# A change to a kernel

A Trainium2 kernel in Tile for eight cores. Each change is traced through the code before it is run; then its result is given, and at the end why.

## The reference

~~~python
import numpy as np
import jax
import jax.numpy as jnp
def _softmax(x, axis=-1):
    return jax.nn.softmax(x, axis=axis)
def _gelu(x):
    return jax.nn.gelu(x, approximate=True)
def _silu(x):
    return jax.nn.silu(x)
def _sigmoid(x):
    return jax.nn.sigmoid(x)
def _layernorm(x, axis=-1, eps=1e-05):
    m = jnp.mean(x, axis=axis, keepdims=True)
    v = jnp.var(x, axis=axis, keepdims=True)
    return (x - m) / jnp.sqrt(v + eps)
def _scatter_add(tgt, idx, src, axis=0):
    return tgt.at[idx].add(src)
def _segment_sum(src, seg, n):
    return jax.ops.segment_sum(src, seg, n)
kernel_name = 'mk_audio_tower_d1_tok_aud1d512_r4_9e9fda'
def setup_float32(seed: int=0):
    np.random.seed(seed)
    _w = jnp.asarray
    def _rec_inputs():
        import jax
        import jax.numpy as jnp
        _rk = jax.random.key(0)
        x = -0.00238186 + 1.00146 * jax.random.normal(jax.random.fold_in(_rk, 1), (64, 5000), jnp.float32)
        return x
    x = _rec_inputs()
    def _L0_tok_setup():
        import jax, jax.numpy as jnp
        import numpy as np
        B, E, G, P = (8, 16, 5000, 128)
        MASK_DENSITY = 0.1
        key = jax.random.key(0)
        k_x, k_w, k_m = jax.random.split(key, 3)
        x = jax.random.normal(k_x, (B, G), dtype=jnp.float32)
        weight = jax.random.normal(k_w, (E, G, P), dtype=jnp.float32) * 0.01
        bias = jnp.zeros((E, P), dtype=jnp.float32)
        mask = (jax.random.uniform(k_m, (G, P)) < MASK_DENSITY).astype(jnp.float32)
        return {'x': x, 'weight': weight, 'bias': bias, 'mask': mask}
    _L0_tok_all = _L0_tok_setup()
    _L0_tok_in = {k: v for k, v in _L0_tok_all.items() if k in ('weight', 'bias', 'mask')}
    del _L0_tok_all
    def _L0_attn_setup():
        import jax, jax.numpy as jnp
        import numpy as np
        EPS = 1e-12
        key = jax.random.key(0)
        x = jax.random.normal(key, (8, 512, 128), dtype=jnp.float32)
        return {'x': x}
    _L0_attn_all = _L0_attn_setup()
    _L0_attn_in = {k: v for k, v in _L0_attn_all.items() if k in ()}
    del _L0_attn_all
    def _L0_ffn_setup():
        import jax, jax.numpy as jnp
        import numpy as np
        B, S, D, F, E, NS, K = (2, 512, 128, 512, 8, 2, 2)
        key = jax.random.key(0)
        ks = jax.random.split(key, 6)
        scale = 0.02
        def p(k, shape):
            return jax.random.normal(k, shape, jnp.float32) * scale
        return {'x': jax.random.normal(ks[0], (B, S, D), jnp.float32), 'gate_w': p(ks[1], (E, D)), 'gate_b': jnp.zeros((E,), jnp.float32), 'sw1': p(ks[2], (NS, F, D)), 'sb1': jnp.zeros((NS, F), jnp.float32), 'sw2': p(ks[3], (NS, D, F)), 'sb2': jnp.zeros((NS, D), jnp.float32), 'rw1': p(ks[4], (E, F, D)), 'rb1': jnp.zeros((E, F), jnp.float32), 'rw2': p(ks[5], (E, D, F)), 'rb2': jnp.zeros((E, D), jnp.float32)}
    _L0_ffn_all = _L0_ffn_setup()
    _L0_ffn_in = {k: v for k, v in _L0_ffn_all.items() if k in ('gate_w', 'gate_b', 'sw1', 'sb1', 'sw2', 'sb2', 'rw1', 'rb1', 'rw2', 'rb2')}
    del _L0_ffn_all
    return {'x': x, 'L0_tok_weight': _L0_tok_in['weight'], 'L0_tok_bias': _L0_tok_in['bias'], 'L0_tok_mask': _L0_tok_in['mask'], 'L0_ffn_gate_w': _L0_ffn_in['gate_w'], 'L0_ffn_gate_b': _L0_ffn_in['gate_b'], 'L0_ffn_sw1': _L0_ffn_in['sw1'], 'L0_ffn_sb1': _L0_ffn_in['sb1'], 'L0_ffn_sw2': _L0_ffn_in['sw2'], 'L0_ffn_sb2': _L0_ffn_in['sb2'], 'L0_ffn_rw1': _L0_ffn_in['rw1'], 'L0_ffn_rb1': _L0_ffn_in['rb1'], 'L0_ffn_rw2': _L0_ffn_in['rw2'], 'L0_ffn_rb2': _L0_ffn_in['rb2']}
def reference_float32(x, L0_tok_weight, L0_tok_bias, L0_tok_mask, L0_ffn_gate_w, L0_ffn_gate_b, L0_ffn_sw1, L0_ffn_sb1, L0_ffn_sw2, L0_ffn_sb2, L0_ffn_rw1, L0_ffn_rb1, L0_ffn_rw2, L0_ffn_rb2):
    import jax
    import jax.numpy as jnp
    def _L0_tok_ref(x, weight, bias, mask):
        import jax, jax.numpy as jnp
        import numpy as np
        B, E, G, P = (8, 16, 5000, 128)
        MASK_DENSITY = 0.1
        W = weight * mask[None, :, :]
        out = jnp.einsum('bg,egp->bep', x, W)
        return out + bias[None, :, :]
    def _L0_attn_ref(x):
        import jax, jax.numpy as jnp
        import numpy as np
        EPS = 1e-12
        xn = x / (jnp.linalg.norm(x, axis=-1, keepdims=True) + EPS)
        scores = jnp.einsum('bid,bjd->bij', xn, xn)
        scores = scores * scores
        weights = jax.nn.softmax(scores, axis=-1)
        context = jnp.einsum('bij,bjd->bid', weights, x)
        return context
    def _L0_ffn_ref(x, gate_w, gate_b, sw1, sb1, sw2, sb2, rw1, rb1, rw2, rb2):
        import jax, jax.numpy as jnp
        import numpy as np
        B, S, D, F, E, NS, K = (2, 512, 128, 512, 8, 2, 2)
        b, s, d = x.shape
        t = x.reshape(-1, d)
        T = t.shape[0]
        hs = jax.nn.gelu(jnp.einsum('td,nfd->ntf', t, sw1) + sb1[:, None, :], approximate=False)
        shared = jnp.einsum('ntf,ndf->td', hs, sw2) + sb2.sum(axis=0)
        logits = t @ gate_w.T + gate_b
        probs = jax.nn.softmax(logits, axis=-1)
        top_v, top_i = jax.lax.top_k(probs, K)
        cw = jnp.zeros_like(probs).at[jnp.arange(T)[:, None], top_i].add(top_v)
        hr = jax.nn.gelu(jnp.einsum('td,efd->etf', t, rw1) + rb1[:, None, :], approximate=False)
        oe = jnp.einsum('etf,edf->etd', hr, rw2) + rb2[:, None, :]
        routed = jnp.einsum('etd,te->td', oe, cw)
        return (shared + routed).reshape(b, s, d)
    h = _L0_tok_ref(x, L0_tok_weight, L0_tok_bias, L0_tok_mask)
    h = h + _L0_attn_ref(_layernorm(h, axis=-1))
    h = h + _L0_ffn_ref(_layernorm(h, axis=-1), L0_ffn_gate_w, L0_ffn_gate_b, L0_ffn_sw1, L0_ffn_sb1, L0_ffn_sw2, L0_ffn_sb2, L0_ffn_rw1, L0_ffn_rb1, L0_ffn_rw2, L0_ffn_rb2)
    return h
_drawn_inputs = setup_float32
def setup_float32(seed=0):
    import zlib
    import numpy as np
    out = dict(_drawn_inputs(seed))
    spreads = {'L0_tok_bias': (0.0, 0.1),
     'L0_ffn_gate_b': (0.0, 0.1),
     'L0_ffn_sb1': (0.0, 0.1),
     'L0_ffn_sb2': (0.0, 0.1),
     'L0_ffn_rb1': (0.0, 0.668),
     'L0_ffn_rb2': (0.0, 0.1)}
    factors = {}
    for name, (base, spread) in spreads.items():
        noise = np.random.default_rng([zlib.crc32(name.encode()), seed]).standard_normal(out[name].shape)
        drawn = base * np.exp(spread * noise) if base else spread * noise
        out[name] = jnp.asarray(drawn.astype(out[name].dtype))
    for name, factor in factors.items():
        out[name] = (out[name] * factor).astype(out[name].dtype)
    return out
def setup_inputs():
    return {k: jnp.asarray(v).astype(jnp.bfloat16) for k, v in setup_float32(0).items()}
def reference(**inputs):
    out = reference_float32(**{k: v.astype(jnp.float32) for k, v in inputs.items()})
    return jax.tree.map(lambda v: v.astype(jnp.bfloat16), out)
~~~

## The kernel

This version passes the check below.

~~~python
import ml_dtypes
import numpy as np
from concourse import bass, mybir
from concourse.masks import make_identity
from concourse.libnrt import PhysicalAddress, get_dma_mask_from_physical, logical_to_physical_core_id
BF = mybir.dt.bfloat16
F32 = mybir.dt.float32
U32 = mybir.dt.uint32
ALU = mybir.AluOpType
ACTF = mybir.ActivationFunctionType
ENG = mybir.EngineType
AX = mybir.AxisListType
GROUPS = [list(range(8))]
NG = 625
PG, JG = 125, 5
PM = 112
BIG = 1e30
SUBS = tuple((e, 1) for e in range(16))
NP = 2
FIN = ((0, 2, 128), (2, 4, 128), (6, 2, 128))
FSEM = (0, 1, NP + 3)
ORDER = {
    13: ((13, (0, 1, 2)),),
    14: ((14, (0, 1, 2)), (13, (3, 4)), (14, (3, 4))),
}
def input_shard_spec():
    g = ("core_a", "core_b", "hbm")
    q = ("core_b", "hbm")
    return {
        "x": (None, g),
        "L0_tok_weight": (None, g, None),
        "L0_tok_mask": (g, None),
        "L0_ffn_rw1": ("core_a", q, None),
        "L0_ffn_rw2": ("core_a", None, q),
        "L0_ffn_sw1": ("core_a", q, None),
        "L0_ffn_sw2": ("core_a", None, q),
        "L0_ffn_rb1": ("core_a", q),
        "L0_ffn_sb1": ("core_a", q),
    }
def _consts():
    a = np.zeros((128, 319), np.float32)
    p = np.arange(128)[:, None]
    q = np.arange(32)[None, :]
    a[:, 0:32] = np.where((p % 32) // 16 == q // 16, 0.0, BIG)
    a[:, 32:160] = np.eye(128) - 1.0 / 128
    b = a[:, 160:]
    for h in range(2):
        for r in range(8):
            for i in range(8):
                b[h * 64 + r * 8 + i, 15 + 2 * h + 16 * i] = 1.0
                b[h * 64 + r * 8 + i, 143 + 2 * i + h] = 1.0
    return a.astype(ml_dtypes.bfloat16)
def kernel(tc, ins, outs):
    nc = tc.nc
    out = outs[0]
    x_d, w_d, m_d = ins["x"], ins["L0_tok_weight"], ins["L0_tok_mask"]
    ca_d = nc.inline_tensor(_consts(), name="kconst")
    with (
        tc.sbuf_pool(name="sb", bufs=1) as sb,
        tc.psum_pool(name="ps", bufs=1) as ps,
        tc.manual_schedule(engines={ENG.PE, ENG.Activation, ENG.DVE, ENG.SP, ENG.Pool}),
    ):
        def st(shape, dt, name):
            return sb.tile(shape, dt, name=name)
        def pt(shape, dt, name, tag):
            return ps.tile(shape, dt, name=name, tag=tag, bufs=1)
        ca = st([128, 319], BF, "ca")
        cb = ca[:, 160:319]
        cc_ = st([16, 128], BF, "cc_")
        idt = st([128, 128], BF, "idt")
        ident = idt[:]
        bigm = ca[:, 0:32]
        cent = ca[:, 32:160]
        x_s = st([64, NG], BF, "x_s")
        mask = st([PG, JG * 128], BF, "mask")
        wt = st([PG, 16, JG * 128], BF, "wt")
        wm = [st([PG, n, JG * 128], BF, f"wm{i}") for i, (_, n) in enumerate(SUBS)]
        part = [st([64, 256], BF, f"part{i}") for i in range(8)]
        got = [st([128, 256], BF, f"got{i}") for i in range(4)]
        fin = [st([q, n * 64 // q, 2, 128], BF, f"fin{r}") for r, n, q in FIN]
        zer = st([128, 512], BF, "zer")
        perm = st([128, 128], F32, "perm")
        xT = st([PG, JG, 64], BF, "xT")
        w1n = st([128, 5, 128], BF, "w1n")
        w2n = st([64, 5, 2, 128], BF, "w2n")
        w1c = st([128, 5, 128], BF, "w1c")
        w2a = st([128, 2, 128], BF, "w2a")
        w1a = st([128, 2, 128], BF, "w1a")
        wsh2 = st([128, 1, 2, 128], BF, "wsh2")
        wsh34 = st([128, 2, 2, 128], BF, "wsh34")
        wall = [st([128, 8, 2, 128], BF, f"wall{k}") for k in range(5)]
        tokb = st([16, 128], BF, "tokb")
        b2s = st([128, 128], BF, "b2s")
        gw = st([8, 128], BF, "gw")
        gwc = st([8, 128], BF, "gwc")
        gb = st([8, 1], BF, "gb")
        gwT = st([128, 8], BF, "gwT")
        wT = st([128, 32], BF, "wT")
        tT = st([128, 128], BF, "tT")
        t = st([128, 128], BF, "t")
        eps = st([128, 1], F32, "eps")
        iota = st([128, 8], F32, "iota")
        cwe = st([128, 32], BF, "cwe")
        cT = st([128, 128], BF, "cT")
        nc.vector.memset(zer[:], 0.0)
        make_identity(nc, idt[:])
        nc.vector.memset(eps[:], 1e-5)
        for f in fin:
            nc.vector.memset(f[:], 0.0)
        junk = st([128, 1], F32, "junk")
        nc.scalar.activation(junk[:], eps[:], ACTF.Sqrt)
        wt1 = pt([128, 512], F32, "wps", "W")
        def warm(wps, n, cols=512):
            for _ in range(n):
                nc.tensor.matmul(wps[:, 0:cols], zer[:, 0:128], zer[:, 0:cols], start=True, stop=True)
        with tc.collective(
            replica_groups=GROUPS,
            shared_outs=[g[:] for g in got] + [w[:] for w in wall + fin],
            sems=NP + 5,
        ) as cc:
            nc.sync.dma_start(out=mask[0:PM, :], in_=m_d[0 : PM * JG, :].rearrange("(p j) d -> p (j d)", j=JG))
            nc.scalar.dma_start(out=x_s[:], in_=x_d[:, :])
            nc.sync.dma_start(
                out=wt[PM:PG, :, :], in_=w_d[:, PM * JG : NG, :].rearrange("e (p j) d -> p e (j d)", j=JG)
            )
            nc.scalar.dma_start(
                out=mask[PM:PG, :], in_=m_d[PM * JG : NG, :].rearrange("(p j) d -> p (j d)", j=JG)
            )
            for e0, n in SUBS:
                for c0, c1 in ((0, 384), (384, 640)) if e0 >= 14 else ((0, 640),):
                    nc.sync.dma_start(
                        out=wt[0:PM, e0 : e0 + n, c0:c1],
                        in_=w_d[e0 : e0 + n, 0 : PM * JG, :].rearrange("e (p j) d -> p e (j d)", j=JG)[:, :, c0:c1],
                    )
            nc.sync.dma_start(out=ca[:], in_=ca_d[:, :])
            rw1, sw1 = ins["L0_ffn_rw1"], ins["L0_ffn_sw1"]
            rw2, sw2 = [ins[f"L0_ffn_{n}"].rearrange("e (p h) f -> p e h f", h=2) for n in ("rw2", "sw2")]
            nc.sync.dma_start(out=w1n[:, 0:2, :], in_=rw1[0:2].rearrange("e f d -> f e d"))
            nc.sync.dma_start(out=w2n[:, 0:2, :, :], in_=rw2[:, 0:2])
            nc.sync.dma_start(out=w1n[:, 2:4, :], in_=rw1[2:4].rearrange("e f d -> f e d"))
            nc.sync.dma_start(out=w1n[:, 4:5, :], in_=sw1.rearrange("e f d -> f e d"))
            nc.sync.dma_start(out=w2n[:, 2:4, :, :], in_=rw2[:, 2:4])
            nc.sync.dma_start(out=w2n[:, 4:5, :, :], in_=sw2)
            nc.gpsimd.dma_start(out=tokb[:], in_=ins["L0_tok_bias"][:, :])
            nc.gpsimd.dma_start(out=gw[:], in_=ins["L0_ffn_gate_w"][:, :])
            nc.gpsimd.dma_start(out=gb[:], in_=ins["L0_ffn_gate_b"][:].rearrange("(e a) -> e a", a=1))
            rb1 = ins["L0_ffn_rb1"].rearrange("(a e) f -> a e f", a=1)
            nc.gpsimd.dma_start(out=w1a[127:128, :, :], in_=rb1[:, 0:2, :])
            for w, k in ((wsh2, 2), (wsh34, 3)):
                nc.gpsimd.dma_start(out=w[127:128, 0:1, 0, :], in_=rb1[:, k : k + 1, :])
            nc.gpsimd.dma_start(
                out=wsh34[127:128, 1:2, 0, :], in_=ins["L0_ffn_sb1"].rearrange("(a e) f -> a e f", a=1)
            )
            nc.gpsimd.memset(tT[:], 1.0)
            nc.gpsimd.tensor_copy(
                cc_[:].rearrange("e (b c) -> e b c", c=16), idt[0:16, 0:16].unsqueeze(1).to_broadcast([16, 8, 16])
            )
            nc.gpsimd.tensor_copy(
                perm[:].rearrange("k (h i) -> k h i", h=2), idt[:].rearrange("k (i h) -> k h i", h=2)
            )
            nc.gpsimd.memset(cwe[:], 0.0)
            nc.gpsimd.memset(cT[:], 0.0)
            nc.gpsimd.memset(cwe[:, 8:10], 1.0)
            nc.gpsimd.memset(b2s[:], 0.0)
            b2dma = []
            for g in range(4):
                b2dma.append(
                    nc.sync.dma_start(out=b2s[32 * g : 32 * g + 8, :], in_=ins["L0_ffn_rb2"][:, :])
                )
                b2dma.append(
                    nc.sync.dma_start(out=b2s[32 * g + 8 : 32 * g + 10, :], in_=ins["L0_ffn_sb2"][:, :])
                )
            nc.gpsimd.iota(
                iota[:], pattern=[[1, 8]], base=0, channel_multiplier=0, allow_small_or_imprecise_dtypes=True
            )
            warm(wt1, 7)
            xps = pt([PG, JG, 64], BF, "xps", "A2")
            for j in range(JG):
                nc.tensor.transpose(xps[:, j, :], x_s[:, j : NG : JG], idt[0:64, 0:64])
            nc.scalar.copy(xT[:], xps[:])
            warm(wt1, 4)
            incs = {}
            pos = []
            for i, (e0, n) in enumerate(SUBS):
                for c0, c1 in ((0, 384), (384, 640)) if e0 >= 13 else ((0, 640),):
                    (nc.gpsimd if (e0, c0) == (13, 384) else nc.vector).tensor_tensor(
                        out=wm[i][:, :, c0:c1],
                        in0=wt[:, e0 : e0 + n, c0:c1],
                        in1=mask[:, c0:c1].unsqueeze(1).to_broadcast([PG, n, c1 - c0]),
                        op=ALU.mult,
                    )
                if e0 == 6:
                    h_ps = pt([128, 128], F32, "h_ps", "B")
                    hT_ps = pt([128, 128], F32, "hT_ps", "W")
                    nc.tensor.matmul(h_ps[:], cc_[:], tokb[:], start=True, stop=False)
                    nc.tensor.matmul(hT_ps[:], tokb[:], cc_[:], start=True, stop=True)
                pos.append(pt([64, n * 128], F32, f"po{i}", f"A{i % 3}"))
                for i2, js in ORDER.get(e0, ((i, range(JG)),)):
                    for j in js:
                        nc.tensor.matmul(
                            pos[i2][:], xT[:, j, :], wm[i2][:, :, j * 128 : (j + 1) * 128],
                            start=(j == 0), stop=(j == JG - 1),
                        )
                    if JG - 1 in js:
                        nc.scalar.copy(part[i2 // 2][:, (i2 % 2) * 128 : (i2 % 2) * 128 + 128], pos[i2][:])
                for q in {9: (4, 0, 1, 2, 3), 14: (5, 6), 15: (7,)}.get(e0, ()):
                    gq, hq = q // 2, q % 2
                    incs[q] = cc.remote_dma_broadcast_einops(
                        got[gq][64 * hq : 64 * hq + 64, :], part[q][:],
                        remote_sem=cc.sems[gq // 3], local_sem=cc.sems[NP + 4],
                        rearrange="R (S b) f -> S (R b) f", sizes=dict(S=8, b=8),
                    )
            hT_v = hT_ps[:].rearrange("d (b e) -> d b e", e=16)
            def consume(i):
                if i == 1:
                    cc.wait_inc(cc.sems[0], sum(incs[j] for j in range(6)), acquire=[g[:] for g in got[0:3]])
                elif i == 3:
                    cc.wait_inc(cc.sems[1], incs[6] + incs[7], acquire=[got[3][:]])
                es = [(4 * i + k, got[i][:, k * 128 : (k + 1) * 128]) for k in range(2)]
                for e, g in es:
                    nc.tensor.matmul(h_ps[:], cb[:, 15 - e : 143 - e], g, start=False, stop=(e == 13))
                for e, g in es:
                    nc.tensor.matmul(
                        hT_v[:, :, e : e + 3 : 2], g, cb[:, 143:159].rearrange("p (b h) -> p b h", h=2),
                        start=False, stop=True, skip_group_check=True,
                    )
            nc.vector.tensor_scalar(
                out=gwc[:], in0=gw[:], scalar1=gw[:, 127:128], scalar2=0.5, op0=ALU.subtract, op1=ALU.mult
            )
            nc.vector.tensor_scalar(out=gwc[:, 127:128], in0=gb[:], scalar1=0.5, scalar2=None, op0=ALU.mult)
            consume(1)
            consume(0)
            consume(2)
            for k in range(2):
                nc.vector.tensor_scalar(
                    out=w1c[:, k, :], in0=w1n[:, k, :], scalar1=w1n[:, k, 127:128], scalar2=None, op0=ALU.subtract
                )
            wp1 = pt([128, 2, 128], BF, "wp1", "A1")
            for k in range(2):
                nc.tensor.transpose(wp1[:, k, :], w1c[:, k, :], ident)
            wp2 = pt([128, 2, 128], BF, "wp2", "A2")
            for k in range(2):
                for hf in range(2):
                    nc.tensor.transpose(wp2[:, k, 64 * hf : 64 * hf + 64], w2n[:, k, hf, :], idt[0:64, 0:64])
            def perm2(ap):
                return ap.rearrange("f e (p h) -> f e h p", h=2)
            def unperm2(ap):
                return ap.rearrange("f e (h p) -> f e h p", h=2)
            nc.vector.tensor_copy(w1a[0:127, :, :], wp1[0:127, :, :])
            def share(k, src):
                incs[10 + k] = cc.remote_dma_broadcast_einops(
                    wall[k][:].rearrange("p r a d -> p r (a d)"), src.rearrange("p a d -> p (a d)"),
                    remote_sem=cc.sems[NP + max(k - 2, 0)], local_sem=cc.sems[NP + 4], repeat="R p f -> S p R f",
                )
            def center(k):
                nc.gpsimd.tensor_scalar(
                    out=w1c[:, k, :], in0=w1n[:, k, :], scalar1=w1n[:, k, 127:128], scalar2=None, op0=ALU.subtract
                )
            center(2)
            center(3)
            consume(3)
            gp = pt([128, 8], BF, "gp", "A0")
            nc.tensor.transpose(gp[:], gwc[:], idt[0:8, 0:8])
            bs1 = st([128, 6], F32, "bs1")
            mv1 = st([128, 2], F32, "mv1")
            hT = st([128, 128], BF, "hT")
            nc.scalar.copy(perm2(w2a[:]), unperm2(wp2[:]))
            nc.scalar.copy(hT[:], hT_ps[:])
            share(0, w2a[:])
            share(1, w1a[:])
            center(4)
            nc.vector.bn_stats(out=bs1[:], in_=h_ps[:])
            nc.vector.bn_aggr(out=mv1[:], in_=bs1[:])
            h = st([128, 128], F32, "h")
            nc.scalar.copy(h[:], h_ps[:])
            pq = st([128, 2], F32, "pq")
            nc.scalar.activation(pq[:, 0:1], mv1[:, 1:2], ACTF.Sqrt, bias=1e-5)
            nc.scalar.activation(pq[:, 1:2], mv1[:, 1:2], ACTF.Sqrt, scale=128.0)
            hm = st([128, 128], F32, "hm")
            nc.gpsimd.tensor_scalar(
                out=hm[:], in0=h[:], scalar1=mv1[:, 0:1], scalar2=None, op0=ALU.subtract
            )
            nc.scalar.activation(junk[:], eps[:], ACTF.Exp)
            wt2 = pt([128, 512], F32, "wt2", "W")
            hC_ps = pt([128, 128], F32, "hC_ps", "A1")
            nc.tensor.matmul(hC_ps[:], cent, hT[:], start=True, stop=True)
            warm(wt2, 2)
            hC = st([128, 128], BF, "hC")
            nc.vector.tensor_copy(hC[:], hC_ps[:])
            G = pt([128, 32], F32, "G", "A2")
            for g in range(4):
                sl = slice(32 * g, 32 * g + 32)
                nc.tensor.matmul(G[sl, :], hC[:, sl], hC[:, sl], start=True, stop=True, tile_position=(0, 32 * g))
            wpa = pt([128, 3, 128], BF, "wpa", "A0")
            wpb = pt([128, 3, 128], BF, "wpb", "B")
            for k in range(3):
                for hf in range(2):
                    nc.tensor.transpose(
                        wpb[:, k, 64 * hf : 64 * hf + 64], w2n[:, k + 2, hf, :], idt[0:64, 0:64]
                    )
            for k in range(3):
                nc.tensor.transpose(wpa[:, k, :], w1c[:, k + 2, :], ident)
            warm(wt2, 1)
            nc.scalar.copy(perm2(wsh2[:, :, 1, :]), unperm2(wpb[:, 0:1, :]))
            nc.vector.scalar_tensor_tensor(
                out=pq[:, 1:2], in0=pq[:, 0:1], scalar=1e-12, in1=pq[:, 1:2], op0=ALU.mult, op1=ALU.add
            )
            nc.vector.tensor_copy(gwT[:], gp[:])
            rq = st([128, 2], F32, "rq")
            nc.vector.reciprocal(out=rq[:], in_=pq[:])
            rrow = st([128, 32], F32, "rrow")
            nc.vector.transpose(out=rrow[:], in_=rq[:, 1:2].to_broadcast([128, 32]))
            P = st([128, 32], F32, "P")
            nc.vector.scalar_tensor_tensor(
                out=P[:], in0=G[:], scalar=rq[:, 1:2], in1=rrow[:], op0=ALU.mult, op1=ALU.mult
            )
            S = st([128, 32], F32, "S")
            nc.vector.scalar_tensor_tensor(
                out=S[:], in0=P[:], scalar=-1.0, in1=P[:], op0=ALU.mult, op1=ALU.mult
            )
            nc.tensor.matmul(wt2[0:32, 0:32], S[:], S[:], start=True, stop=True)
            warm(wt2, 1)
            warm(wt2, 1, 256)
            ns = st([128, 32], F32, "ns")
            nmx = st([128, 1], F32, "nmx")
            nc.vector.tensor_tensor_reduce(
                out=ns[:], in0=bigm, in1=S[:], scale=1.0, scalar=3e38, op0=ALU.add, op1=ALU.min,
                accum_out=nmx[:],
            )
            ew = st([128, 32], BF, "ew")
            rs = st([128, 1], F32, "rs")
            nc.scalar.activation(ew[:], ns[:], ACTF.Exp, bias=nmx[:], scale=-1.0)
            xl = st([128, 128], BF, "xl")
            nc.vector.tensor_scalar(
                out=xl[:], in0=hm[:], scalar1=rq[:, 0:1], scalar2=None, op0=ALU.mult
            )
            nc.vector.tensor_copy(wsh34[0:127, :, 0, :], wpa[0:127, 1:3, :])
            nc.vector.transpose(out=wT[:], in_=ew[:])
            nc.vector.reduce_sum(out=rs[:], in_=ew[:], axis=AX.X)
            nc.vector.tensor_copy(wsh2[0:127, 0, 0, :], wpa[0:127, 0, :])
            rr = st([128, 1], F32, "rr")
            hce = st([128, 129], F32, "hce")
            hc = hce[:, 0:128]
            nc.vector.tensor_scalar(
                out=hce[:, 128:129], in0=rs[:], scalar1=float(np.sqrt(128e-5)), scalar2=None, op0=ALU.mult
            )
            c_ps = pt([128, 128], F32, "c_ps", "A1")
            for g in range(4):
                sl = slice(32 * g, 32 * g + 32)
                nc.tensor.matmul(
                    c_ps[sl, :], wT[sl, :], xl[sl, :], start=True, stop=True, tile_position=(32 * g, 32 * g)
                )
            warm(wt2, 2)
            share(2, wsh2[:, 0, :, :])
            nc.vector.scalar_tensor_tensor(
                out=hc, in0=hm[:], scalar=rs[:], in1=c_ps[:], op0=ALU.mult, op1=ALU.add
            )
            sq = st([128, 129], F32, "sq")
            ssq = st([128, 1], F32, "ssq")
            nc.vector.tensor_tensor_reduce(
                out=sq[:], in0=hce[:], in1=hce[:], scale=1.0, scalar=0.0, op0=ALU.mult, op1=ALU.add,
                accum_out=ssq[:],
            )
            warm(wt2, 3)
            nc.vector.tensor_copy(perm2(wsh34[:, :, 1, :]), unperm2(wpb[:, 1:3, :]))
            for k in range(3, 5):
                share(k, wsh34[:, k - 3, :, :])
            sd = st([128, 1], F32, "sd")
            nc.scalar.activation(sd[:], ssq[:], ACTF.Sqrt, scale=1.0 / 128)
            r2 = st([128, 1], F32, "r2")
            nc.vector.reciprocal(out=r2[:], in_=sd[:])
            nc.vector.reciprocal(out=rr[:], in_=rs[:])
            nc.vector.tensor_scalar(out=t[:], in0=hc, scalar1=r2[:], scalar2=None, op0=ALU.mult)
            h2 = st([128, 128], F32, "h2")
            nc.vector.scalar_tensor_tensor(
                out=h2[:], in0=c_ps[:], scalar=rr[:], in1=h[:], op0=ALU.mult, op1=ALU.add
            )
            tT_ps = pt([128, 128], BF, "tT_ps", "W")
            nc.tensor.transpose(tT_ps[:], t[:], ident)
            oh = pt([128, 128], F32, "oh", "A2")
            nc.tensor.matmul(oh[:], perm[:], h2[:], start=True, stop=True)
            nc.vector.tensor_copy(
                tT[0:127, :].rearrange("d (h p) -> d h p", h=2),
                tT_ps[0:127, :].rearrange("d (p h) -> d h p", h=2),
            )
            lg_ps = pt([128, 8], F32, "lg_ps", "B")
            top = st([128, 8], F32, "top")
            idx = st([128, 8], U32, "idx")
            idf = st([128, 2], F32, "idf")
            th = st([128, 8], F32, "th")
            sel0 = st([128, 8], F32, "sel0")
            sel1 = st([128, 8], F32, "sel1")
            d1 = st([128, 8], F32, "d1")
            pe = st([128, 8], F32, "pe")
            se = st([128, 1], F32, "se")
            cw = st([128, 8], F32, "cw")
            def gate_a():
                nc.vector.max(out=top[:], in_=lg_ps[:])
            def gate_b():
                nc.vector.tensor_scalar(out=d1[:], in0=th[:], scalar1=1.0, scalar2=None, op0=ALU.add)
                nc.vector.max_index(out=idx[:], in_max=top[:], in_values=lg_ps[:])
                nc.vector.tensor_copy(idf[:], idx[:, 0:2])
                nc.vector.tensor_scalar(
                    out=sel0[:], in0=iota[:], scalar1=idf[:, 0:1], scalar2=None, op0=ALU.is_equal
                )
                nc.vector.tensor_scalar(
                    out=sel1[:], in0=iota[:], scalar1=idf[:, 1:2], scalar2=None, op0=ALU.is_equal
                )
                nc.vector.reciprocal(out=d1[:], in_=d1[:])
                nc.vector.tensor_tensor(out=sel0[:], in0=sel0[:], in1=sel1[:], op=ALU.add)
                nc.vector.tensor_scalar(
                    out=pe[:], in0=d1[:], scalar1=-0.5, scalar2=None, op0=ALU.add, op1=ALU.add, accum_out=se[:]
                )
                nc.vector.reciprocal(out=se[:], in_=se[:])
                for dst in (cwe[:, 0:8], cw[:]):
                    nc.vector.scalar_tensor_tensor(
                        out=dst, in0=pe[:], scalar=se[:], in1=sel0[:], op0=ALU.mult, op1=ALU.mult
                    )
            acc = [st([128, 128], F32, f"acc{a}") for a in range(2)]
            accb = [st([128, 128], BF, f"accb{a}") for a in range(2)]
            res = st([128, 128], BF, "res")
            hgs = {}
            def W1(k, r):
                return wall[1][:, r, k, :] if k < 2 else wall[k][:, r, 0, :]
            def W2(k, r):
                return wall[0][:, r, k, :] if k < 2 else wall[k][:, r, 1, :]
            def mm1(k):
                if k == 0:
                    cc.wait_inc(cc.sems[NP], sum(incs[10 + j] for j in range(3)), acquire=[w[:] for w in wall[0:3]])
                if k > 2:
                    cc.wait_inc(cc.sems[NP + k - 2], incs[10 + k], acquire=[wall[k][:]])
                cuts = {0: (0, 2, 8), 3: (0, 4, 8), 4: (0, 5, 7, 8)}.get(k, (0, 8))
                if k == 0:
                    hps = [pt([128, 2, 128], F32, "hp00", "W"), pt([128, 6, 128], F32, "hp01", "A0")]
                else:
                    hps = [pt([128, 8, 128], F32, f"hp{k}", f"A{k % 3}")]
                def hp(r0, r1):
                    if k == 0 and r0 >= 2:
                        return hps[1][:, r0 - 2 : r1 - 2, :]
                    return hps[0][:, r0:r1, :]
                for r in range(8):
                    if (k, r) == (0, 2):
                        nc.tensor.matmul(lg_ps[:], tT[:], gwT[:], start=True, stop=True)
                        gate_a()
                    nc.tensor.matmul(hp(r, r + 1)[:, 0, :], W1(k, r), tT[:], start=True, stop=True)
                for r0, r1 in zip(cuts, cuts[1:]):
                    hg = st([128, r1 - r0, 128], BF, f"hg{k}{r0}")
                    nc.scalar.activation(hg[:], hp(r0, r1), ACTF.Gelu)
                    for r in range(r0, r1):
                        hgs[k, r] = hg[:, r - r0, :]
                    if (k, r0) == (0, 0):
                        nc.scalar.activation(th[:], lg_ps[:], ACTF.Tanh, bias=top[:, 0:1], scale=-1.0)
            os_ = {}
            def mm2(k, pe_only=False, dve_only=False):
                if k < 4:
                    if not dve_only:
                        if k >= 2:
                            os_[k] = [
                                pt([128, 128], F32, f"o{k}{a}", tag)[:]
                                for a, tag in enumerate(("B", "A2") if k == 2 else ("W", "A0"))
                            ]
                        else:
                            o = pt([128, 2, 128], F32, f"o{k}", "BW"[k % 2])
                            os_[k] = [o[:, a, :] for a in range(2)]
                        for a in range(2):
                            for c in range(4):
                                nc.tensor.matmul(
                                    os_[k][a], hgs[k, 4 * a + c], W2(k, 4 * a + c),
                                    start=(c == 0), stop=(c == 3),
                                )
                    if pe_only:
                        return
                    o = os_[k]
                    for a in range(2):
                        e = 4 * a + k
                        if (k, a) == (0, 1):
                            nc.vector.tensor_scalar(
                                out=acc[1][:], in0=o[a], scalar1=cw[:, e : e + 1], scalar2=None, op0=ALU.mult
                            )
                        else:
                            dst = accb[a] if k == 3 else acc[a]
                            nc.vector.scalar_tensor_tensor(
                                out=dst[:], in0=o[a], scalar=cw[:, e : e + 1], in1=acc[a][:],
                                op0=ALU.mult, op1=ALU.add,
                            )
                    if k == 3:
                        nc.vector.tensor_tensor(out=accb[0][:], in0=accb[0][:], in1=accb[1][:], op=ALU.add)
                else:
                    for r in range(8):
                        nc.tensor.matmul(osh[:], hgs[k, r], W2(k, r), start=False, stop=(r == 7))
                    nc.vector.tensor_tensor(out=res[:], in0=osh[:], in1=accb[0][:], op=ALU.add)
            mm1(0)
            nc.vector.tensor_copy(acc[0][:], oh[:])
            mm1(1)
            mm1(2)
            gate_b()
            for g in range(4):
                sl = slice(32 * g, 32 * g + 32)
                nc.vector.transpose(out=cT[sl, sl], in_=cwe[sl, :])
            mm2(0, pe_only=True)
            mm1(3)
            mm2(0, dve_only=True)
            mm2(1)
            mm1(4)
            mm2(2)
            mm2(3)
            osh = pt([128, 128], F32, "osh", "B")
            nc.tensor.matmul(osh[:], cT[:], b2s[:], start=True, stop=False)
            mm2(4)
            cc.wait_inc(
                cc.sems[NP + 4], len(incs) * nc.gpsimd.remote_dma_broadcast_local_sem_inc,
                acquire_for_writing=[p[:] for p in part] + [w2a[:], w1a[:], wsh2[:], wsh34[:]],
                block_collective=True,
            )
            for arm in tc.SwitchCoreId([ENG.Pool], n=256):
                rank = arm.logical % 8
                node = arm.node_id_4
                if True:
                    dst = PhysicalAddress.from_phys(
                        logical_to_physical_core_id(arm.logical - rank, node), node_id=node
                    )
                    mask_ = get_dma_mask_from_physical(arm.pa.phys, dst.phys)
                    fi = [i for i, (r, n, q) in enumerate(FIN) if r <= rank < r + n][0]
                    p0 = 64 * (rank - FIN[fi][0]) % FIN[fi][2]
                    slot = 64 * (rank - FIN[fi][0]) // FIN[fi][2]
                    pieces = [
                        (
                            [bass.Src(res[64 * hf : 64 * hf + 64, :])],
                            [
                                bass.Dst(
                                    fin[fi][p0 : p0 + 64, slot, hf, :],
                                    rid=dst.rid, pnc=dst.pnc, write_sem=cc.sems[FSEM[fi]].sem,
                                )
                            ],
                        )
                        for hf in range(2)
                    ]
                    cc.remote_dma_fused([bass.RemoteDMATransfer(dma_engine_mask=mask_, pieces=pieces)])
                if not rank:
                    for i, (r0, n, _) in enumerate(FIN):
                        tot = 0
                        for r in range(r0, r0 + n):
                            src = logical_to_physical_core_id(arm.logical + r, node)
                            tot += bin(get_dma_mask_from_physical(src, arm.pa.phys)).count("1")
                        cc.wait_inc(cc.sems[FSEM[i]], tot, acquire=[fin[i][:]])
        o_v = out[:, :, :].flatten()
        for f, (r, n, q) in zip(fin, FIN):
            o_dma = nc.sync.dma_start(
                out=o_v[r * 16384 : (r + n) * 16384].rearrange("(s q f) -> q s f", q=q, f=256),
                in_=f[:].rearrange("q s h d -> q s (h d)"),
            )
            if not r:
                for d in b2dma[0:3]:
                    tc.add_manual_dep(o_dma.ins, d.ins.name, mybir.DependencyInfo(mybir.DependencyClass.Sync, mybir.DependencyReason.DATA), reason="b2s loaded")
~~~

## The check

Each version is built for the chip and then run in the instruction-level simulator with its race detector on. The run must end, and the outputs must be finite and agree with the reference within bounds. A version can fail by a data race, a semaphore race, a deadlock, NaN or inf, wrong values, a read of memory that it has not written, or a refusal by the build. The simulator fills memory that was never written with NaN and refuses most reads of bytes that still belong to an earlier tile. Tile gives a tile its slot at its first write; tiles of one tag take their slots in the order in which the code first writes them, while other ready work may be reordered; a deadlock over slots is found when the kernel is built. The race detector takes semaphore waits and drains, with what follows from them, as order. Queue order serves between TensorE's matmuls and transposes, except in the row-tile case below; on another engine it does not order a compute instruction's write after an earlier compute instruction's read, whatever the distance. It also counts as data races, when nothing orders them, two engines on one PSUM bank and 32-partition quadrant, reads included; two matmuls from different row tiles of one tiling mode into one bank and quadrant; and two Pool instructions in which different Q7 cores both read or both write the same 16 partitions, the cores being counted from each operand's start partition. A wait on an engine's compute instruction covers its earlier compute instructions. Most reads of SBUF or PSUM bytes last written under another tensor's name are refused, padding included.

## Change 1, to the kernel above

~~~diff
--- before.py
+++ after.py
@@ -141,7 +141,6 @@
             nc.sync.dma_start(out=w1n[:, 4:5, :], in_=sw1.rearrange("e f d -> f e d"))
             nc.sync.dma_start(out=w2n[:, 2:4, :, :], in_=rw2[:, 2:4])
             nc.sync.dma_start(out=w2n[:, 4:5, :, :], in_=sw2)
-            nc.gpsimd.dma_start(out=tokb[:], in_=ins["L0_tok_bias"][:, :])
             nc.gpsimd.dma_start(out=gw[:], in_=ins["L0_ffn_gate_w"][:, :])
             nc.gpsimd.dma_start(out=gb[:], in_=ins["L0_ffn_gate_b"][:].rearrange("(e a) -> e a", a=1))
             rb1 = ins["L0_ffn_rb1"].rearrange("(a e) f -> a e f", a=1)
@@ -179,11 +178,18 @@
                 nc.tensor.transpose(xps[:, j, :], x_s[:, j : NG : JG], idt[0:64, 0:64])
             nc.scalar.copy(xT[:], xps[:])
             warm(wt1, 4)
+            def after(later, earlier):
+                tc.add_manual_dep(
+                    later.ins,
+                    earlier.ins.name,
+                    mybir.DependencyInfo(mybir.DependencyClass.Sync, mybir.DependencyReason.DATA),
+                    reason="issue order",
+                )
             incs = {}
             pos = []
             for i, (e0, n) in enumerate(SUBS):
                 for c0, c1 in ((0, 384), (384, 640)) if e0 >= 13 else ((0, 640),):
-                    (nc.gpsimd if (e0, c0) == (13, 384) else nc.vector).tensor_tensor(
+                    prod = (nc.gpsimd if (e0, c0) == (13, 384) else nc.vector).tensor_tensor(
                         out=wm[i][:, :, c0:c1],
                         in0=wt[:, e0 : e0 + n, c0:c1],
                         in1=mask[:, c0:c1].unsqueeze(1).to_broadcast([PG, n, c1 - c0]),
@@ -192,8 +198,6 @@
                 if e0 == 6:
                     h_ps = pt([128, 128], F32, "h_ps", "B")
                     hT_ps = pt([128, 128], F32, "hT_ps", "W")
-                    nc.tensor.matmul(h_ps[:], cc_[:], tokb[:], start=True, stop=False)
-                    nc.tensor.matmul(hT_ps[:], tokb[:], cc_[:], start=True, stop=True)
                 pos.append(pt([64, n * 128], F32, f"po{i}", f"A{i % 3}"))
                 for i2, js in ORDER.get(e0, ((i, range(JG)),)):
                     for j in js:
@@ -203,6 +207,8 @@
                         )
                     if JG - 1 in js:
                         nc.scalar.copy(part[i2 // 2][:, (i2 % 2) * 128 : (i2 % 2) * 128 + 128], pos[i2][:])
+                if e0 == 9:
+                    after(nc.gpsimd.dma_start(out=tokb[:], in_=ins["L0_tok_bias"][:, :]), prod)
                 for q in {9: (4, 0, 1, 2, 3), 14: (5, 6), 15: (7,)}.get(e0, ()):
                     gq, hq = q // 2, q % 2
                     incs[q] = cc.remote_dma_broadcast_einops(
@@ -218,11 +224,11 @@
                     cc.wait_inc(cc.sems[1], incs[6] + incs[7], acquire=[got[3][:]])
                 es = [(4 * i + k, got[i][:, k * 128 : (k + 1) * 128]) for k in range(2)]
                 for e, g in es:
-                    nc.tensor.matmul(h_ps[:], cb[:, 15 - e : 143 - e], g, start=False, stop=(e == 13))
+                    nc.tensor.matmul(h_ps[:], cb[:, 15 - e : 143 - e], g, start=(e == 4), stop=(e == 13))
                 for e, g in es:
                     nc.tensor.matmul(
                         hT_v[:, :, e : e + 3 : 2], g, cb[:, 143:159].rearrange("p (b h) -> p b h", h=2),
-                        start=False, stop=True, skip_group_check=True,
+                        start=(e == 4), stop=False, skip_group_check=True,
                     )
             nc.vector.tensor_scalar(
                 out=gwc[:], in0=gw[:], scalar1=gw[:, 127:128], scalar2=0.5, op0=ALU.subtract, op1=ALU.mult
@@ -258,7 +264,9 @@
                 )
             center(2)
             center(3)
+            nc.tensor.matmul(h_ps[:], cc_[:], tokb[:], start=False, stop=False)
             consume(3)
+            nc.tensor.matmul(hT_ps[:], tokb[:], cc_[:], start=False, stop=True, skip_group_check=True)
             gp = pt([128, 8], BF, "gp", "A0")
             nc.tensor.transpose(gp[:], gwc[:], idt[0:8, 0:8])
             bs1 = st([128, 6], F32, "bs1")
@@ -551,4 +559,4 @@
             )
             if not r:
                 for d in b2dma[0:3]:
-                    tc.add_manual_dep(o_dma.ins, d.ins.name, mybir.DependencyInfo(mybir.DependencyClass.Sync, mybir.DependencyReason.DATA), reason="b2s loaded")
+                    after(o_dma, d)
~~~

### Trace

1. The diff, hunk by hunk.
- Hunk 1 removes the early Pool-queue load of `tokb` ([16,128] bf16).
- Hunk 2 adds a helper `after` (a Sync dependency) and binds the product instruction to `prod`.
- Hunk 3 removes the two bias matmuls at `e0 == 6` (into `h_ps`, tag B, and `hT_ps`, tag W).
- Hunk 4 adds the `tokb` load at `e0 == 9`, tied to `prod`, before the five broadcasts.
- Hunk 5 changes flags in `consume`: `start=(e == 4)` for both targets, and `stop=False` for `hT_v`.
- Hunk 6 adds the h bias matmul before `consume(3)` and the hT bias matmul after it.
- Hunk 7 replaces the output's manual dependency call with `after(o_dma, d)`.

2. Hunks 1 and 4: who writes `tokb` before it is read? The only writer is `nc.gpsimd.dma_start(out=tokb[:], ...)`, now recorded in the trip `e0 == 9`. The only readers are `cc_[:], tokb[:]` and `tokb[:], cc_[:]`, both recorded after `consume(2)`. The writer precedes both in program text, so Tile records read-after-write edges and TensorE waits on the DMA's full count. `cc_` is written by Pool before the loop, unchanged. No other instruction touches `tokb`, and its name gives it its own slot with bufs=1. This closes.

3. Hunk 2: what is `prod` when used? For e0 = 0 to 12 the range tuple has one entry, so `prod` is that trip's only product. At e0 = 9, `(e0, c0)` is (9, 0), which is not (13, 384), so `prod` is the VectorE product writing `wm[9]`. Later rebinding at 13, 14 and 15 happens after the call. The dependency object is the one the old output line used, with `.ins` and `.ins.name`.

4. Can the added wait form a cycle? Pool's order in this region is the setup memsets and copies, iota, the `tokb` DMA (waiting on product 9), the broadcasts of parts 4, 0, 1, 2, 3, then the Pool product for e0 = 13.
- Product 9 on VectorE needs `wt[:, 9:10]`, loaded on the SP queue, and `mask`, loaded on the SP and ACT queues.
- VectorE's earlier instructions are memsets and products 0 to 8, none of which needs Pool work after iota.
- The identity and `cc_` that PE needs come earlier.
- The next Pool instruction after the load sends `part[4]`, whose second half is the copy of `pos[9]`, which already needs product 9. The Pool queue is therefore held by nothing it would not soon have waited for.
- The Pool product at 13 comes after both, as before.

There is no cycle.

5. Does the moved load disturb the Pool DMA count? There were seven plain Pool DMAs (`tokb`, `gw`, `gb`, `w1a`, `wsh2`, `wsh34`, `sb1`), and there are still seven, with `tokb` last. Their waits are Tile's own. The broadcasts keep `cc.sems`, and `len(incs)` stays 8 + 5 = 13, so the final local wait has the same count.

6. Hunk 3: pool slots. Tag W was `wt1`, `hT_ps`, `wt2`, and so on; tag B was `h_ps`, `wpb`, `lg_ps`, and so on. First writes of `hT_ps` and `h_ps` move to `consume(1)`, still after the last `warm(wt1, 4)`. They also stay before `wt2` and `wpb`, which are first written after the copies of hT and h are recorded. `hT_v` is only a view, made before any write. The order within each tag is unchanged. The po tiles use A0 to A2 and are not involved.

7. Hunk 5, `h_ps`. The calls are `consume(1)`, `consume(0)`, `consume(2)`, `consume(3)`, with e = 4i + k, so e runs 4, 5, 0, 1, 8, 9, 12, 13. The first is e = 4, with weights `cb[:, 11:139]` (128 columns) and `got[1][:, 0:128]`. Its output is all [128,128] with start=True, so every element is overwritten. The rest accumulate. Bias enters between 9 and 12 with start=False and stop=False, and e = 13 carries the stop. The sum is the old one in another order, in fp32.

8. Hunk 5, `hT_ps`: is start on a partial write sound? At e = 4 the output is `hT_v[:, :, 4:7:2]`, which is columns 4 and 6 of each of 8 blocks, 16 columns in all. By the Trainium skill's PSUM page, a start clears the written-bits of the whole 2 KiB bank over the written quadrants (here all four) and overwrites the addressed columns. A strided output sets bits only on its own columns.
- e = 5 then goes to columns 5, 7; e = 0 to 0, 2; e = 1 to 1, 3.
- e = 8 goes to 8, 10; e = 9 to 9, 11; e = 12 to 12, 14; e = 13 to 13, 15.

Each meets clear bits and overwrites, and the eight sets cover 0 to 15 exactly once. No later start hits this bank before the copy: `wp1`, `wp2` and `gp` are in A1, A2 and A0, while `wt2` comes after the copy. Stale `wps` data is never added, because its bits are cleared at e = 4.

9. Is the bias into hT complete? It comes after `consume(3)`, so all 128 columns have been written and their bits are set. `tokb[:], cc_[:]` with start=False adds bias to every element. Had it stood before `consume(3)`, columns 12 to 15 would have been overwritten by bias and then accumulated onto, which gives the same sum. Both orders hold. `nc.scalar.copy(hT[:], hT_ps[:])` is recorded afterwards.

10. Group checks on hT. Every hT matmul, the bias included, has `skip_group_check=True`. The last one has `stop=True`, and the Trainium skill's PSUM page says the stop flag has no effect on hardware. `h_ps` is an ordinary group of one start and one stop on one region, so its bias without the skip sits inside an open group. Whether a start=False write to clear-bit columns counts as a read of old bytes is settled by the simulator following the written-bits: it overwrites.

11. Row tiles: do K = 16 bias matmuls next to K = 128 ones conflict? The bias operands start at partition 0, and so do the `got` and `cb` operands. They are not two different row tiles of one tiling mode, since one kind spans the full array. The Trainium skill's TensorE page says matmuls start and complete in program order, so writes into the bank land in order. Operand start partitions and dtypes (bf16 with bf16) are legal, and the PSUM output is fp32.

12. PSUM bank users. `h_ps` is read by `bn_stats` and `scalar.copy`, both recorded after e = 13. `hT_ps` is read by one ACT copy after the bias. Between `consume(1)` and those reads only TensorE touches banks B and W. VectorE's and ACT's other PSUM reads (`wp1`, `wp2`) lie in A1 and A2. No cross-engine overlap appears.

13. Hunk 7. `after(o_dma, d)` issues the same call for `b2dma[0:3]`; only the reason text differs. The helper was defined earlier in the same function, so the name resolves after the collective block.

14. Weighing. The riskiest new access is the first hT matmul that starts a bank while writing only 16 of 128 columns, followed by start=False writes elsewhere. It is closed by `start=(e == 4)` clearing the full bank, by disjoint covering columns, and by the bias coming last. The added Pool wait is implied by the broadcast that follows. No fault remains; some uncertainty is left in the treatment of the partial group. The forecast is a pass.

Verdict before the run: it passes the check (chance of passing: 88 in 100).

### Result

The version passed the check.

## Why change 1 passed

A near version gave wrong values:

~~~text
AssertionError: relative error 1.811857e-01 > 2e-2
assert 0.18118573582481062 < 0.02
~~~

From that version to this one:

~~~diff
--- before.py
+++ after.py
@@ -229,5 +229,5 @@
                     nc.tensor.matmul(
                         hT_v[:, :, e : e + 3 : 2], g, cb[:, 143:159].rearrange("p (b h) -> p b h", h=2),
-                        start=True, stop=(i == 3), skip_group_check=True,
+                        start=(e == 4), stop=False, skip_group_check=True,
                     )
             nc.vector.tensor_scalar(
~~~

The place most easily broken is `hT_ps`, whose accumulation is now opened by a matmul that writes only part of the bank. The deciding rule is on the Trainium skill's PSUM page: a start clears the written-bits of the whole 2 KiB bank over the written quadrants and leaves the data. A later matmul without start adds where a bit is set and overwrites where it is clear.

With `start=(e == 4)` the bank is cleared once. The calls e = 4, 5, 0, 1, 8, 9, 12, 13 each set 16 fresh columns, together all 128. The last matmul, `nc.tensor.matmul(hT_ps[:], tokb[:], cc_[:], start=False, ...)`, then finds every bit set and adds the bias.

In the near version `start=True` stood on every call. Each call cleared the bits of the earlier ones, though their data stayed. After e = 13 only columns 13 and 15 of each 16-column block had bits, so the bias matmul overwrote 14 of every 16 columns, 112 of 128, with bias alone. `hT` and the attention scores built from it were wrong. That accounts for `relative error 1.811857e-01 > 2e-2`, with no error raised earlier. The `stop` argument differs too, but by the page it does nothing on hardware.

In the kernel before change 1 the bias matmul came first, with `start=True`, and all later ones had `start=False`.

The trace in hindsight. The forecast was right. Step 8 decided it, with step 9: one start at e = 4 clears the bank, eight disjoint sets of 16 columns cover all 128, and the bias comes last onto set bits. The near version's failure turns on the same bits. 

The pass settles for the simulator the doubt left in steps 10 and 14, about the group that opens on a partial write and carries `skip_group_check=True`. No step rested on left-out lines. The trace did not follow what a start on every call would have done, which is the near version's fault.

To carry over. When a full-width matmul moves from the start to the end of a PSUM accumulation built from partial-column writes, check that exactly one start, on the first write to the bank and quadrants it covers, precedes it, since any later start on the same bank and quadrants clears the bits of columns already written and the final matmul overwrites them.
